# A change to a kernel

A Trainium2 kernel in raw Bass. Each change is traced through the code before it is run; then its result is given, and at the end why.

## The inputs

From the reference program:

~~~python
kernel_name = 'mk_conv_preact_d2_conv_nhwc64_r2_83c83b'
~~~

The reference program's inputs, by name, type and shape:

~~~text
x: float32 [32, 64, 32, 32]
L0_conv_qkv_w: float32 [64, 192]
L0_conv_qkv_b: float32 [192]
L0_conv_proj_w: float32 [64, 64]
L0_conv_proj_b: float32 [64]
L0_conv_meta_w1: float32 [2, 128]
L0_conv_meta_b1: float32 [128]
L0_conv_meta_w2: float32 [128, 4]
L0_conv_meta_b2: float32 [4]
L0_conv_tau: float32 [4]
L0_conv_ln1_g: float32 [64]
L0_conv_ln1_b: float32 [64]
L0_conv_ln2_g: float32 [64]
L0_conv_ln2_b: float32 [64]
L0_conv_ffn_w1: float32 [64, 256]
L0_conv_ffn_b1: float32 [256]
L0_conv_ffn_w2: float32 [256, 64]
L0_conv_ffn_b2: float32 [64]
L1_conv_conv_w: float32 [16, 64]
L1_conv_W1: float32 [448, 448]
L1_conv_b1: float32 [448]
L1_conv_W2: float32 [448, 448]
L1_conv_b2: float32 [448]
L1_conv_out_w: float32 [64, 7]
~~~

## The kernel

This version passes the check below. Parts that the changes do not touch are left out, as marked.

~~~python
from contextlib import ExitStack
import numpy as np
import concourse.bass as bass
from concourse import mybir
F32 = mybir.dt.float32
U32 = mybir.dt.uint32
ALU = mybir.AluOpType
ACT = mybir.ActivationFunctionType
X = mybir.AxisListType.X
B, C, H, W = 32, 64, 32, 32
PAIRS = B // 2
PIX = H * W
WS, SHIFT, HEADS = 8, 4, 4
DH = C // HEADS
TOK = WS * WS
UNITS = 2 * PAIRS
COLS = 512
# ... lines 18 to 20 left out
META = 128
SPAN = 2 * WS - 1
NORM_FLOOR = 1e-18
HALVES = ((0, 64), (64, 128))
# ... lines 25 to 27 left out
TOP = 6
OC = C // 10 + 1
INDIM = TOP * C + TOK
MT = INDIM // 4
OUTDIM = TOK * OC
def after(eng, sem, count, limit=None):
    if isinstance(count, int):
        if limit is not None:
            count = min(count, limit)
        if count <= 0:
            return
    eng.wait_ge(sem, count)
def there(index, limit):
    return not isinstance(index, int) or 0 <= index < limit
def build(nc, x, qkv_w, proj_w, meta_w1, meta_b1, meta_w2, meta_b2, ffn_w1, ffn_b1, ffn_w2,
          conv_w, mlp_w1, mlp_b1, mlp_w2, mlp_b2, out_w, c_vecs, c_consts, c_rel, c_mask, c_iota,
          rec_dram, bias_dram, out):
    with ExitStack() as whole:
        def sb(stack, name, shape, dt=F32):
            return stack.enter_context(nc.sbuf_tensor(name, shape, dt))
        def ps(stack, name, shape):
            return stack.enter_context(nc.psum_tensor(name, shape, F32))
        def sem(stack, name):
            return stack.enter_context(nc.semaphore(name))
# ... lines 52 to 55 left out
        ident, sum_image, spread_all, spread_even, spread_odd, spread_image = (
# ... lines 57 to 67 left out
        def gather_pieces(j):
            for wi in range(2):
                r = 16 * j + WS * wi + SHIFT
                rows = [(r, 0, WS)] if r + WS <= H else [(r, 0, H - r), (0, H - r, WS)]
# ... lines 72 to 79 left out
        def group_norm(stage, raw, dst, arrived, rstd_ps):
# ... lines 81 to 88 left out
            def sum_rows(eng, bank, src):
                for e in range(2):
                    for g in range(4):
                        at = 128 * (2 * g + e)
# ... lines 93 to 180 left out
        with ExitStack() as stage:
# ... lines 182 to 205 left out
            hid = sb(stage, "hid", [META, SPAN * SPAN])
# ... lines 207 to 209 left out
            hid_ps = ps(stage, "hid_ps", [128, COLS])
# ... lines 211 to 230 left out
            def bias_scalar(act):
# ... lines 232 to 237 left out
                for qx in range(WS):
                    first = WS - 1 - qx
                    last = act.activation(by_dy[:, :, qx], by_dist[:, :, first:first + WS], ACT.Copy)
                last.then_inc(by_dy_ready, 1)
            def bias_spread(act):
                act.wait_ge(by_dy_ready, 1)
                for qy in range(WS):
                    first = WS - 1 - qy
# ... lines 246 to 275 left out
            with nc.Block() as block:
# ... lines 277 to 285 left out
                def _(act):
                    act.preload_act_table_set(EXP_LN)
                    for dst, src in meta_loads:
                        act.dma_start(dst, src).then_inc(meta_in, 16)
# ... lines 290 to 294 left out
                def _(pool):
                    pool.memset(wv[:, :], 0.0).then_inc(zeroed, 1)
                    pool.wait_ge(zeroed, 1)
                    for dst, src in loads:
                        pool.dma_start(dst, src).then_inc(w_in, 16)
# ... lines 300 to 303 left out
                def _(dve):
                    links = [0]
                    def link(ins):
                        links[0] += 1
                        ins.then_inc(chain, 1)
                        dve.wait_ge(chain, links[0])
# ... lines 310 to 339 left out
        with ExitStack() as stage:
            s = {k: sem(stage, k) for k in (
# ... lines 342 to 362 left out
            forward_zero = sem(stage, "forward_zero")
            def rows(n):
# ... lines 365 to 380 left out
            def values(pe, p):
                if there(p, PAIRS):
                    pe.wait_ge(s["k_out"], 2 * p + 2)
                    for j in range(2):
                        for n in range(4):
                            cols = slice(128 * n, 128 * (n + 1))
# ... lines 387 to 415 left out
            def score(pe, p, q):
                if there(p, PAIRS):
# ... lines 418 to 421 left out
                    for i, m, w in WINDOWS:
                        at = slice(TOK * (4 * i + 2 * m + w), TOK * (4 * i + 2 * m + w + 1))
# ... lines 424 to 427 left out
                    last.then_inc(s["scores"], 1)
# ... lines 429 to 436 left out
            def mix(pe, p, a):
                if there(p, PAIRS):
                    pe.wait_ge(s["exped"], 8 * p + 4 * a + 4)
                    if a == 0:
                        if there(p + 1, PAIRS):
                            pe.wait_ge(s["queries"], 2 * (p + 1) + 2)
                        else:
                            pe.wait_ge(s["normed"], 2 * (p - 2) + 2)
                    else:
                        pe.wait_ge(s["heads"], 2 * p + 1)
                        if there(p + 2, PAIRS):
                            pe.wait_ge(s["q_out"], 2 * (p + 2) + 2)
                    for i, m, w in WINDOWS:
                        at = 4 * i + 2 * m + w
                        for j in range(2):
                            for hp in range(2):
                                pe.matmul(b_ps[0][rows(2 * j + hp), TOK * at:TOK * (at + 1)], vd[p % 2][:, WIN * j + at, a, hp],
                                          pt[a][2 * hp + j][:, 2 * i + m, TOK * w:TOK * (w + 1)], start=True, stop=True)
                    for j in range(2):
                        for hp in range(2):
                            last = pe.matmul(b_ps[1][rows(2 * j + hp), :], ones, pt[a][2 * hp + j][:, :, :],
                                             start=True, stop=True)
                    last.then_inc(s["mixed"], 1)
# ... lines 460 to 492 left out
            def copy_keys(act, p, a):
                if there(p, PAIRS):
                    act.wait_ge(s["k_ps"], p + 1)
                    after(act, s["keys_odd"], 2 * (p - 1) + a + 1)
                    act.activation(k_sb[a][:, :], a_ps[a][:, :], ACT.Identity, bias=bk).then_inc(s["k_out"], 1)
            def copy_queries(act, p, a):
                if there(p, PAIRS):
                    act.wait_ge(s["q_ps"], p + 1)
                    after(act, s["queries"], 2 * (p - 1) + a + 1)
                    act.activation(q_sb[a][:, :], b_ps[a][:, :], ACT.Identity, bias=bq).then_inc(s["q_out"], 1)
            def norm_log(act, p):
                if there(p, PAIRS):
                    act.wait_ge(s["norm_ps"], p + 1)
                    after(act, s["second_spread"], p)
                    act.activation(rn[:, :], n_ps[:, :], ACT.Ln, bias=eps[:, 1:2]).then_inc(s["norm_ln"], 1)
# ... lines 508 to 521 left out
            def exponent(act, p, b):
                if there(p, PAIRS):
# ... lines 524 to 526 left out
                    act.activation(pt[a][2 * hp + j][:, :, :], t_ps[:, :, :], ACT.Exp).then_inc(s["exped"], 1)
            def sum_recip(act, p, a):
                if there(p, PAIRS):
                    act.wait_ge(s["mixed"], 2 * p + a + 1)
# ... lines 531 to 534 left out
            def copy_projected(act, p, j):
                if there(p, PAIRS):
                    act.wait_ge(s["proj_ps"], p + 1)
                    after(act, s["unrolled"], 2 * (p - 1) + j + 1)
                    act.activation(cc[j][:, :], a_ps[j][:, :], ACT.Identity, bias=bp[:, 0:1]).then_inc(s["proj_out"], 1)
            def by_rows(act, p, j):
                if there(p, PAIRS):
                    act.wait_ge(s["skipped"], 2 * p + j + 1)
                    for i in range(2):
                        half = slice(TOK * 4 * i, TOK * 4 * (i + 1))
# ... lines 545 to 547 left out
            def var_log(act, p):
                if there(p, PAIRS):
                    act.wait_ge(s["var_ps"], p + 1)
                    after(act, s["rstd_ps"], p)
                    act.activation(rv[:, :], n_ps[0:C, :], ACT.Ln, bias=eps[0:C, 0:1]).then_inc(s["var_ln"], 1)
# ... lines 553 to 556 left out
            def bias_max(dve, p, b):
                if there(p, PAIRS):
                    n, hp, j = 8 * p + b, b // 2 % 2, b % 2
                    dve.wait_ge(s["scores"], n // 2 + 1)
# ... lines 561 to 564 left out
                    dve.tensor_reduce(mx[n % KEPT][:, :], sc[n % KEPT][:, :, :, :].rearrange("c m h k -> c (m h) k"),
                                      X, ALU.max).then_inc(s["row_max"], 1)
# ... lines 567 to 572 left out
            def scale_queries(dve, p, a):
                if there(p, PAIRS):
                    dve.wait_ge(s["first_spread"], p + 1)
                    after(dve, s["scores"], 4 * (p - 2) + 2 * a + 2)
                    dve.tensor_tensor(qu[p % 2][a][:, :], b_ps[a][:, :], q_sb[a][:, :], ALU.mult).then_inc(s["queries"], 1)
            def divide(dve, p, a):
                if there(p, PAIRS):
                    dve.wait_ge(s["sum_recip"], 2 * p + a + 1)
                    after(dve, s["proj_ps"], p - 1)
                    dve.tensor_tensor(ob[p % 2][a][:, :], b_ps[0][:, :], rsum[:, :], ALU.mult).then_inc(s["heads"], 1)
# ... lines 583 to 587 left out
            def square(pool, p, a, src, dst, arrived, done):
                if there(p, PAIRS):
                    pool.wait_ge(s[arrived], 2 * p + a + 1)
                    after(pool, s["norm_ps"], p)
                    pool.tensor_tensor(dst[a][:, :], src[a][:, :], src[a][:, :], ALU.mult).then_inc(s[done], 1)
            def square_projected(pool, p, j):
                if there(p, PAIRS):
                    pool.wait_ge(s["proj_out"], 2 * p + j + 1)
                    after(pool, s["var_ps"], p)
                    pool.tensor_tensor(csq[j][:, :], cc[j][:, :], cc[j][:, :], ALU.mult).then_inc(s["csq"], 1)
# ... lines 598 to 604 left out
            def skip(pool, p, j):
                if there(p, PAIRS):
                    pool.wait_ge(s["normed"], 2 * p + j + 1)
                    pool.tensor_tensor(cc[j][:, :], xu[:, 2 * p + j], cc[j][:, :], ALU.add).then_inc(s["skipped"], 1)
# ... lines 609 to 694 left out
            with nc.Block() as block:
# ... lines 696 to 709 left out
                def _(sp):
                    sp.wait_ge(forward_zero, 1)
                    for dst, src in forward_loads:
                        sp.dma_start(dst, src).then_inc(forward_in, 16)
# ... lines 714 to 719 left out
        SIDE = C + 2
        TURN = 2 * SIDE
        x1 = sb(whole, "x1", [128, PAIRS, PIX])
        iota = sb(whole, "iota", [128, TOK])
        iota_in = sem(whole, "iota_in")
        yt = flat[:, 0:PAIRS * 8 * TURN].rearrange("c (p g a n) -> c p g a n", p=PAIRS, g=8, a=2)
        with ExitStack() as stage:
            s = {k: sem(stage, "f_" + k) for k in (
# ... lines 728 to 738 left out
            x_back = [sem(stage, f"x_back{k}") for k in range(2)]
# ... lines 740 to 758 left out
            def rows(n):
                return slice(32 * n, 32 * (n + 1))
            def hidden(pe, i, k, half):
                u = 4 * i + k
                if there(u, UNITS):
# ... lines 764 to 766 left out
                    last.then_inc(s["hid_ps"], 1)
# ... lines 768 to 793 left out
            def sum_rows(pe, src):
                for e in range(2):
                    for g in range(4):
                        at = 128 * (2 * g + e)
                        last = pe.matmul(n_ps[rows(g), 0:128], group_rows, src[:, at:at + 128], start=(e == 0), stop=(e == 1))
                return last
            def pair_sum(pe, b, k):
                p = 2 * b + k
                if there(p, PAIRS):
# ... lines 803 to 811 left out
                    sum_rows(pe, x1[:, p]).then_inc(s["sum_ps"], 1)
# ... lines 813 to 817 left out
            def pair_square_sum(pe, b, k):
                p = 2 * b + k
                if there(p, PAIRS):
# ... lines 821 to 827 left out
                    for e in range(2):
                        for g in range(4):
                            at = 128 * (2 * g + e)
# ... lines 831 to 833 left out
            def gelu(act, i, k):
                u = 4 * i + k
                if there(u, UNITS):
                    after(act, s["out_ps"], u - 1)
                    for m in range(4):
                        if m % 2 == 0:
                            act.wait_ge(s["hid_ps"], 2 * u + m // 2 + 1)
                        act.activation(hs[:, u % 2, m], h_ps[m], ACT.Gelu, bias=fb1s[:, m // 2:m // 2 + 1])\
                           .then_inc(s["gelu"], 1)
            def copy_output(act, i, k):
                u = 4 * i + k
                if there(u, UNITS):
                    act.wait_ge(s["out_ps"], u + 1)
                    after(act, s["placed"], u - 7)
                    act.activation(cc[:, u % 8], c_ps[:, :], ACT.Identity, bias=fb2[:, 0:1]).then_inc(s["out"], 1)
            def rstds(act, b):
                if there(b, SETS):
# ... lines 851 to 853 left out
                    act.activation(rv[:, :], n_ps[:, :], ACT.Ln, bias=eps[:, 0:1]).then_inc(s["ln"], 1)
# ... lines 855 to 879 left out
            def place(dve, b, k):
                u = 4 * b + k
                if there(u, UNITS):
# ... lines 883 to 887 left out
                    for r0, c0, t0, t1, w0, w1 in unroll_pieces(j):
                        dst, src = (t.rearrange("c (h w) -> c h w", w=W)[:, r0:r0 + t1 - t0, c0:c0 + w1 - w0]
# ... lines 890 to 917 left out
            BATCHES = ((0, EARLY), (EARLY, PAIRS))
# ... lines 919 to 933 left out
            def turn_var(pe, b):
                first, last_pair = BATCHES[b]
# ... lines 936 to 944 left out
            def spread_pixels(pe, b):
                first, last_pair = BATCHES[b]
# ... lines 947 to 951 left out
            def turn_job(pe, j):
                p, half = j // 2, j % 2
# ... lines 954 to 967 left out
            def turn_rstds(act, b):
                first, last_pair = BATCHES[b]
                at = slice(2 * first, 2 * last_pair)
                act.wait_ge(s["turn_var"], b + 1)
                act.activation(turn_rstd[:, at], c_ps[0:W, at], ACT.Ln, bias=eps[0:W, 0:1]).then_inc(s["turn_rstd"], 1)
                act.wait_ge(s["turn_rstd"], 2 * b + 1)
                act.activation(turn_rstd[:, at], turn_rstd[:, at], ACT.Exp, scale=-0.5).then_inc(s["turn_rstd"], 1)
# ... lines 975 to 1094 left out
            with nc.Block() as block:
                @block.sync
                def _(sp):
                    for lo, hi in HALVES:
                        sp.dma_start(cw_in[lo:hi, :], conv_w).then_inc(s["w_in"], 16)
                    sp.dma_start(iota[:, :], c_iota).then_inc(iota_in, 16)
                    for p in range(PAIRS):
                        after(sp, s["placed"], 2 * p - 2)
                        for a, (lo, hi) in enumerate(HALVES):
                            sp.dma_start(xr[lo:hi, p % 2], x_pairs[a, :, p]).then_inc(x_back[p % 2], 16)
                @block.gpsimd
                def _(pool):
# ... lines 1107 to 1109 left out
                    for a, (lo, hi) in enumerate(HALVES):
                        first = SIDE * a
# ... lines 1112 to 1114 left out
                    for a, (lo, hi) in enumerate(HALVES):
                        first = SIDE * a + C
# ... lines 1117 to 1120 left out
                    for e in range(2):
                        last = pool.tensor_copy(
                            to_pixels[:, e].rearrange("w (b h x) -> w b h x", b=2, h=WS),
                            ident[0:W, 16 * e:16 * (e + 1)].rearrange("w (b x) -> w b x", b=2).unsqueeze(2)
                            .broadcast_to([W, 2, WS, WS]))
                    last.then_inc(s["zero"], 1)
                    for p in range(PAIRS):
                        pool.wait_ge(s["centred"], p + 1)
                        after(pool, s["sq_ps"], p - 1)
                        pool.tensor_tensor(square[:, p % 2], xs[:, p], xs[:, p], ALU.mult).then_inc(s["square"], 1)
                @block.vector
                def _(dve):
                    links = [0]
                    def link(ins):
                        links[0] += 1
                        ins.then_inc(s["chain"], 1)
                        dve.wait_ge(s["chain"], links[0])
                    dve.wait_ge(forward_in, 16 * len(forward_loads))
                    link(dve.tensor_reduce(fsum[:, :, 0], fw2_in[:, :, :], X, ALU.add))
                    link(dve.tensor_scalar(fsum[:, :, 1], fsum[:, :, 0], -1.0 / C, None, ALU.mult))
                    link(dve.tensor_tensor(fw2[:, :, :], fw2_in[:, :, :],
                                           fsum[:, :, 1].unsqueeze(2).broadcast_to([128, 2, C]), ALU.add))
                    dve.wait_ge(s["b2_mean"], 1)
                    link(dve.tensor_tensor(fb2[:, :], ffn_bias, c_ps[:, 0:1], ALU.subtract))
                    link(dve.tensor_tensor(fb1s[:, :], fb1[:, :], c_ps[:, 1:3], ALU.add))
                    link(dve.tensor_tensor(b12[:, :], b1, b2, ALU.add))
                    assert links[0] == FORWARD_LINKS
# ... lines 1148 to 1156 left out
                        last = pe.matmul(c_ps[:, m + 1:m + 2], fw1[:, 0, m], b1, start=True, stop=True)
                    last.then_inc(s["b2_mean"], 1)
                    for n in STEPS:
                        tensor_step(pe, n)
                    tensor_drain(pe)
                @block.scalar
                def _(act):
                    act.wait_ge(forward_in, 16 * len(forward_loads))
                    act.wait_ge(s["chain"], FORWARD_LINKS)
                    for n in range(SETS + 1):
                        scalar_step(act, n)
                    turn_rstds(act, 0)
                    for j in range(2 * EARLY):
                        take_turned(act, j)
                    turn_rstds(act, 1)
                    for j in range(2 * EARLY + 1, JOBS, 2):
                        take_turned(act, j)
        scores = sb(whole, "scores_sb", [128, PAIRS, 8, 2])
        tail_in = sem(whole, "tail_in")
        tail_zero = sem(whole, "tail_zero")
        w1 = sb(whole, "w1", [128, TOP // 2, INDIM])
        w1s = sb(whole, "w1s", [128, INDIM])
        w2 = sb(whole, "w2", [MT, 4, OUTDIM])
        mb = sb(whole, "mb", [MT, 4])
        mb2r = sb(whole, "mb2r", [128, OUTDIM])
        ow = sb(whole, "ow", [128, 128])
        PICKS = 32
        r = sb(whole, "r", [128, 2, 64, PICKS])
        st_t = sb(whole, "st_t", [128, 2, 256])
        tail_loads = [(w1[:, :, :], mlp_w1[0:TOP * C].rearrange("(s k) n -> k s n", k=2 * C)),
                      (w2[:, :, :], mlp_w2.rearrange("(m k) n -> k m n", k=MT)), (mb[:, :], mlp_b1),
                      (mb2r[:, :], mlp_b2.rearrange("(a n) -> a n", a=1).broadcast_to([128, OUTDIM]))]
        for a, (lo, hi) in enumerate(HALVES):
            tail_loads += [(w1s[lo:hi, :], mlp_w1[TOP * C:INDIM])]
# ... lines 1191 to 1201 stand in the diff
            top = sb(stage, "top", [128, 4, 8])
            tidx = sb(stage, "tidx", [128, 4, 8], U32)
            tidf = sb(stage, "tidf", [128, 4, 8])
            zeros = sb(stage, "zeros", [128, TOK])
            sel = sb(stage, "sel", [128, TOP, 4, TOK])
            picked = [sb(stage, f"picked{k}", [128, 4, 128]) for k in range(2)]
            feat = sb(stage, "feat", [128, TOP // 2, 2, 256])
            hid = sb(stage, "mlp_hid", [MT, 4, COLS])
            rec = r[:, :, :, :].rearrange("c t n x -> c (t n x)")[:, 0:4 * OUTDIM].rearrange("c (t n) -> c t n", t=4)
# ... lines 1211 to 1218 stand in the diff
                    psb[n % 2][lo:hi, 0:384].rearrange("c (s p a) -> c s p a", s=3, a=2))
            def spread_feat(copy, n, a):
                lo, hi = HALVES[a]
                src = psb[6 + n % 2][lo:hi, :].rearrange("c (m x) -> c m x", x=PICKS)[:, :, 0:4 * TOP]
                src = src.rearrange("c m (b s q a) -> c m b s q a", b=2, q=2, a=2)
                for q, (q_lo, q_hi) in enumerate(HALVES):
# ... lines 1225 to 1250 stand in the diff
                        for a, (lo, hi) in enumerate(HALVES):
                            sp.dma_start(out_pairs[a, :, p], x1[lo:hi, p]).then_inc(s["stored"], 16)
                    for p in range(PAIRS):
                        store(p)
                    sp.wait_ge(s["stored"], 32 * PAIRS)
                @block.gpsimd
                def _(pool):
                    pool.memset(ow[:, :], 0.0).then_inc(tail_zero, 1)
                    pool.memset(st_t[:, :, :], 0.0)
                    for t in range(2):
                        last = pool.memset(r[:, t], 0.0)
                    last.then_inc(tail_zero, 1)
                @block.vector
                def _(dve):
                    links = [0]
                    def link(ins):
# ... lines 1267 to 1383 stand in the diff
                            p, gp, j = 2 * n + m // 8, m % 8, m % 4
                            last = pe.matmul(psb[4 + n % 2][PICKS * j:PICKS * (j + 1), 128 * (m // 4):128 * (m // 4 + 1)],
                                             r[:, p // 8, 8 * (p % 8) + gp], yt[:, p, gp, :, 0:C], start=True, stop=True)
# ... lines 1387 to 1434 stand in the diff
    ident = np.eye(128, dtype=np.float32)
    image = (rows[:, None] // C == rows[None, :] // C).astype(np.float32)
    half, head, copy = rows // DH % 2, rows // 4 % HEADS, rows % 4
    same = (half[:, None] == rows[None, :] // C) & (head[:, None] == rows[None, :] % C // DH) & (copy[:, None] == 0)
    spreads = [same, same & (head[:, None] % 2 == 0), same & (head[:, None] % 2 == 1),
               (half[:, None] == rows[None, :] // C) & (rows[:, None] % DH == 0)]
    spreads = [a.astype(np.float32) for a in spreads]
    part = rows[0:2 * DH]
    sum_heads = ((rows[:, None] // C == part[None, :] // DH)
                 & (rows[:, None] % C // DH == part[None, :] // 4 % HEADS)).astype(np.float32)
    at = np.arange(1 - WS, WS)
    rel = -np.stack(np.meshgrid(at, at, indexing="ij"), 0).reshape(2, -1).astype(np.float32)
    rel = (np.sign(rel) * np.log1p(np.abs(rel))).astype(np.float32)
    mask = np.zeros((128, 2, 2, TOK), np.float32)
    for low in range(2):
        for m in range(2):
            for w in range(2):
                ty, tx = np.arange(TOK) // WS, np.arange(TOK) % WS
                region = 2 * (low & (ty >= WS - SHIFT)) + ((m & w) & (tx >= WS - SHIFT))
                differ = region[:, None] != region[None, :]
                mask[TOK * w:TOK * (w + 1), low, m] = np.where(differ, -100.0, 0.0)
    iota = np.tile(np.arange(TOK, dtype=np.float32), (128, 1))
    return {"c_consts": np.concatenate([ident, image, *spreads, sum_heads], axis=1), "c_rel": rel, "c_mask": mask,
            "c_iota": iota}
_L0 = ["qkv_w", "proj_w", "meta_w1", "meta_b1", "meta_w2", "meta_b2", "ffn_w1", "ffn_b1", "ffn_w2"]
_VECTORS = ["qkv_b", "proj_b", "ln1_g", "ln1_b", "ln2_g", "ln2_b", "ffn_b2", "tau"]
_L1 = ["conv_w", "W1", "b1", "W2", "b2", "out_w"]
_INS = ["x"] + [f"L0_conv_{n}" for n in _L0] + [f"L1_conv_{n}" for n in _L1]
def kernel(**inputs):
    import concourse.bacc as _bacc
    from concourse.bass_utils import run_bass_kernel_spmd as _run
    nc = _bacc.Bacc("TRN2", target_bir_lowering=False, num_devices=1)
    arrays, args = {}, []
# ... lines 1468 to 1471 left out
    vectors = np.concatenate([a.reshape(-1, C) for a in vectors.values()]).T
    vectors = np.ascontiguousarray(np.concatenate([np.tile(vectors, (2, 1)), tau_rows[:, None]], axis=1))
    given["L1_conv_b1"] = given["L1_conv_b1"].reshape(4, MT).T
# ... lines 1475 to 1480 left out
    args.append(nc.dram_tensor("rec_scratch", (512, OUTDIM), F32, kind="Internal").ap())
    args.append(nc.dram_tensor("bias_scratch", (HEADS, TOK * TOK), F32, kind="Internal").ap())
    args.append(nc.dram_tensor("out_0_dram", (B, C, H, W), F32, kind="ExternalOutput").ap())
# ... lines 1484 to 1486 left out
~~~

## The check

Each version is built for the chip and then run in the instruction-level simulator with its race detector on. The run must end, and the outputs must be finite and agree with the reference within bounds. A version can fail by a data race, a semaphore race, a deadlock, NaN or inf, wrong values, a read of memory that it has not written, or a refusal by the build. The simulator fills memory that was never written with NaN and refuses most reads of bytes that still belong to an earlier tile. The race detector takes semaphore waits and drains, with what follows from them, as order. Queue order serves between TensorE's matmuls and transposes, except in the row-tile case below; on another engine it does not order a compute instruction's write after an earlier compute instruction's read, whatever the distance. It also counts as data races, when nothing orders them, two engines on one PSUM bank and 32-partition quadrant, reads included; two matmuls from different row tiles of one tiling mode into one bank and quadrant; and two Pool instructions in which different Q7 cores both read or both write the same 16 partitions, the cores being counted from each operand's start partition. A wait on an engine's compute instruction covers its earlier compute instructions. Most reads of SBUF or PSUM bytes last written under another tensor's name are refused, padding included.

## Change 1, to the kernel above

~~~diff
--- before.py
+++ after.py
@@ -1191,11 +1191,11 @@
             tail_loads += [(ow[32 * q + OC * a:32 * q + OC * (a + 1), lo:hi], out_w) for q in range(4)]
         with ExitStack() as stage:
             s = {k: sem(stage, "t_" + k) for k in (
-                "own", "rows", "exped", "pick", "picked_t", "picked_a", "picked_b", "st_t", "st_copied", "gathered",
-                "gathered_copied", "feat_ps", "feat_a", "feat_b", "hid_ps", "hid", "rec_ps", "rec", "mixed",
+                "own", "rows", "exped", "pick", "picked_t", "picked_a", "picked_b", "st_copied", "gathered",
+                "gathered_copied", "feat_ps", "feat_a", "feat_b", "feat_c", "hid_ps", "hid", "rec_ps", "rec", "mixed",
                 "added", "stored")}
             rec_out = [sem(stage, f"rec_out{h}") for h in range(2)]
-            rec_in = [sem(stage, f"rec_in{h}") for h in range(2)]
+            rec_in = [sem(stage, f"rec_in{k}") for k in range(4)]
             e = sb(stage, "e", [128, 4, TOK])
             pr, st, cm = (sb(stage, n, [128, 4, TOK]) for n in ("pr", "st", "cm"))
             esum = sb(stage, "esum", [128, 4])
@@ -1211,8 +1211,9 @@
             grid = xs[:, 0:4]
             psb = [ps(stage, f"bank{k}", [128, COLS]) for k in range(8)]
             ROW_TILES = (0, 2, 1, 3)
-            def spread_picks(copy, n, t, half, b):
+            def spread_picks(copy, n, b):
                 lo, hi = HALVES[b]
+                t, half = n // 2, n % 2
                 return copy(
                     r[lo:hi, t, :, 2 * (TOP * b + 3 * half):2 * (TOP * b + 3 * half + 3)]
                     .rearrange("c p (s a) -> c s p a", a=2),
@@ -1225,26 +1226,30 @@
                     last = copy(feat[q_lo:q_hi, :, a, 32 * n:32 * (n + 1)].rearrange("c s (m b) -> c m b s", b=2),
                                 src[:, :, :, :, q, a])
                 return last
-            def spread_rec(eng, h, a):
-                eng.wait_ge(rec_out[h], 32)
-                rows = rec_dram[256 * a + 128 * h:256 * a + 128 * (h + 1)]
-                for q in range(4):
-                    first = 32 * q + OC * a
-                    src = rows.rearrange("(k q g) (o l) -> q o k g l", k=2, q=4, l=TOK)[q]
-                    dst = grid[first:first + OC, 2 * h:2 * h + 2].rearrange("o k (g l) -> o k g l", l=TOK)
-                    for k in range(2):
-                        eng.dma_start(dst[:, k], src[:, k]).then_inc(rec_in[h], 16)
+            MIX_BANKS = ((4, 5, 6, 7), (0, 1, 2, 3))
+            MIX_SETS = (0, 0, 1, 0, 1, 0, 1, 0)
+            def mix_bank(u, q):
+                return psb[MIX_BANKS[MIX_SETS[u]][q]]
             with nc.Block() as block:
                 @block.sync
                 def _(sp):
                     sp.wait_ge(tail_zero, 1)
                     for dst, src in tail_loads:
                         sp.dma_start(dst, src).then_inc(tail_in, 16)
-                    for i, t in enumerate(ROW_TILES):
-                        sp.wait_ge(s["rec"], i + 1)
-                        sp.dma_start(rec_dram[128 * t:128 * (t + 1), :], rec[:, t]).then_inc(rec_out[i // 2], 16)
-                        if i % 2 == 1:
-                            spread_rec(sp, i // 2, 0)
+                    for h in range(2):
+                        for i in range(2):
+                            t = ROW_TILES[2 * h + i]
+                            sp.wait_ge(s["rec"], 2 * h + i + 1)
+                            sp.dma_start(rec_dram[128 * t:128 * (t + 1), :], rec[:, t]).then_inc(rec_out[h], 16)
+                        sp.wait_ge(rec_out[h], 32)
+                        for k in range(2):
+                            for a in range(2):
+                                rows = rec_dram[256 * a + 128 * h:256 * a + 128 * (h + 1)]
+                                for q in range(4):
+                                    first = 32 * q + OC * a
+                                    src = rows.rearrange("(k q g) (o l) -> q o k g l", k=2, q=4, l=TOK)[q]
+                                    dst = grid[first:first + OC, 2 * h:2 * h + 2].rearrange("o k (g l) -> o k g l", l=TOK)
+                                    sp.dma_start(dst[:, k], src[:, k]).then_inc(rec_in[2 * h + k], 16)
                     out_pairs = out.rearrange("(a p) c h w -> a c p (h w)", a=2)
                     def store(p):
                         sp.wait_ge(s["added"], 8 * (p // 4) + p % 4 + 5)
@@ -1267,117 +1272,155 @@
                         links[0] += 1
                         ins.then_inc(s["pick"], 1)
                         dve.wait_ge(s["pick"], links[0])
-                    for b, (lo, hi) in enumerate(HALVES):
-                        last = dve.tensor_copy(scores[lo:hi], yt[lo:hi, :, :, :, C + b])
-                    last.then_inc(s["own"], 1)
+                    def own(h):
+                        for b, (lo, hi) in enumerate(HALVES):
+                            last = dve.tensor_copy(scores[lo:hi, 8 * h:8 * (h + 1)], yt[lo:hi, 8 * h:8 * (h + 1), :, :, C + b])
+                        last.then_inc(s["own"], 1)
+                    full = [128, 2, TOK]
+                    def choose(h):
+                        tiles = range(2 * h, 2 * h + 2)
+                        at = slice(2 * h, 2 * h + 2)
+                        dve.wait_ge(s["exped"], h + 1)
+                        link(dve.tensor_reduce(esum[:, at], e[:, at, :], X, ALU.add))
+                        link(dve.reciprocal(esum[:, at], esum[:, at]))
+                        link(dve.tensor_tensor(pr[:, at, :], e[:, at, :], esum[:, at].unsqueeze(2).broadcast_to(full), ALU.mult))
+                        for t in tiles:
+                            last = dve.max(top[:, t], pr[:, t])
+                        link(last)
+                        for t in tiles:
+                            last = dve.max_index(tidx[:, t], top[:, t], pr[:, t])
+                        link(last)
+                        link(dve.tensor_copy(tidf[:, at, :], tidx[:, at, :]))
+                    def weigh(h):
+                        tiles = range(2 * h, 2 * h + 2)
+                        at = slice(2 * h, 2 * h + 2)
+                        for k in range(TOP):
+                            last = dve.tensor_tensor(sel[:, k, at], iota[:, :].unsqueeze(1).broadcast_to(full),
+                                                     tidf[:, at, k:k + 1].broadcast_to(full), ALU.is_equal)
+                        link(last)
+                        link(dve.tensor_reduce(st[:, at, :].rearrange("c t l -> c (t l)"),
+                                               sel[:, :, at, :].rearrange("c k t l -> c (t l) k"), X, ALU.add))
+                        for t in tiles:
+                            last = dve.tensor_tensor_scan(cm[:, t], st[:, t], zeros[:, :], 0.0, ALU.add, ALU.add)
+                        link(last)
+                        link(dve.tensor_tensor(cm[:, at, :], cm[:, at, :], st[:, at, :], ALU.mult))
+                        link(dve.tensor_tensor(st[:, at, :], st[:, at, :], pr[:, at, :], ALU.subtract))
+                        link(dve.tensor_tensor(st[:, at, :], st[:, at, :], pr[:, at, :], ALU.add))
+                        for k in range(TOP):
+                            last = dve.scalar_tensor_tensor(sel[:, k, at].rearrange("c t l -> c (t l)"),
+                                                            cm[:, at, :].rearrange("c t l -> c (t l)"), float(k + 1),
+                                                            st[:, at, :].rearrange("c t l -> c (t l)"),
+                                                            ALU.is_equal, ALU.mult)
+                        link(last)
+                    def take_picks(h):
+                        dve.wait_ge(tail_zero, 2)
+                        for n in range(2 * h, 2 * h + 2):
+                            dve.wait_ge(s["picked_t"], n + 1)
+                            spread_picks(dve.tensor_copy, n, 0).then_inc(s["picked_a"], 1)
+                        for b, (lo, hi) in enumerate(HALVES):
+                            last = dve.tensor_copy(
+                                st_t[lo:hi].rearrange("c a (n b) -> c a n b", b=2)[:, :, 64 * h:64 * (h + 1), b],
+                                psb[1][lo:hi, 384:512].rearrange("c (n a) -> c a n", a=2))
+                        last.then_inc(s["st_copied"], 1)
+                    def take_feat(n):
+                        dve.wait_ge(s["feat_ps"], n + 1)
+                        spread_feat(dve.tensor_copy, n, 0).then_inc(s["feat_c"], 1)
+                    def take_rec(h):
+                        dve.wait_ge(tail_in, 16 * len(tail_loads))
+                        for i in range(2):
+                            dve.wait_ge(s["rec_ps"], 2 * h + i + 1)
+                            dve.tensor_tensor(rec[:, ROW_TILES[2 * h + i]], psb[i][:, 0:OUTDIM], mb2r[:, :], ALU.add)\
+                               .then_inc(s["rec"], 1)
+                    def add(u):
+                        k, half = u // 2, u % 2
+                        dve.wait_ge(s["mixed"], u + 1)
+                        for q in range(4):
+                            v = x1[:, 4 * k + q, COLS * half:COLS * (half + 1)]
+                            dve.tensor_tensor(v, v, mix_bank(u, q)[:, :], ALU.add).then_inc(s["added"], 1)
+                    own(0)
+                    own(1)
                     dve.memset(zeros[:, :], 0.0)
                     dve.wait_ge(iota_in, 16)
-                    dve.wait_ge(s["exped"], 2)
-                    full = [128, 4, TOK]
-                    link(dve.tensor_reduce(esum[:, :], e[:, :, :], X, ALU.add))
-                    link(dve.reciprocal(esum[:, :], esum[:, :]))
-                    link(dve.tensor_tensor(pr[:, :, :], e[:, :, :], esum[:, :].unsqueeze(2).broadcast_to(full), ALU.mult))
-                    for t in range(4):
-                        last = dve.max(top[:, t], pr[:, t])
-                    link(last)
-                    for t in range(4):
-                        last = dve.max_index(tidx[:, t], top[:, t], pr[:, t])
-                    link(last)
-                    link(dve.tensor_copy(tidf[:, :, :], tidx[:, :, :]))
-                    for k in range(TOP):
-                        last = dve.tensor_tensor(sel[:, k], iota[:, :].unsqueeze(1).broadcast_to(full),
-                                                 tidf[:, :, k:k + 1].broadcast_to(full), ALU.is_equal)
-                    link(last)
-                    link(dve.tensor_reduce(st[:, :, :].rearrange("c t l -> c (t l)"),
-                                           sel[:, :, :, :].rearrange("c k t l -> c (t l) k"), X, ALU.add))
-                    for t in range(4):
-                        last = dve.tensor_tensor_scan(cm[:, t], st[:, t], zeros[:, :], 0.0, ALU.add, ALU.add)
-                    link(last)
-                    link(dve.tensor_tensor(cm[:, :, :], cm[:, :, :], st[:, :, :], ALU.mult))
-                    link(dve.tensor_tensor(st[:, :, :], st[:, :, :], pr[:, :, :], ALU.subtract))
-                    link(dve.tensor_tensor(st[:, :, :], st[:, :, :], pr[:, :, :], ALU.add))
-                    for k in range(TOP):
-                        last = dve.scalar_tensor_tensor(sel[:, k].rearrange("c t l -> c (t l)"),
-                                                        cm[:, :, :].rearrange("c t l -> c (t l)"), float(k + 1),
-                                                        st[:, :, :].rearrange("c t l -> c (t l)"),
-                                                        ALU.is_equal, ALU.mult)
-                    link(last)
+                    choose(0)
+                    weigh(0)
                     assert links[0] == N_PICK
-                    dve.wait_ge(tail_zero, 2)
-                    for n in range(4):
-                        dve.wait_ge(s["picked_t"], n + 1)
-                        spread_picks(dve.tensor_copy, n, n // 2, n % 2, 0).then_inc(s["picked_a"], 1)
-                    dve.wait_ge(s["st_t"], 1)
-                    for b, (lo, hi) in enumerate(HALVES):
-                        last = dve.tensor_copy(st_t[lo:hi].rearrange("c a (n b) -> c a n b", b=2)[:, :, :, b],
-                                               psb[2][lo:hi, 0:256].rearrange("c (n a) -> c a n", a=2))
-                    last.then_inc(s["st_copied"], 1)
-                    for n in range(8):
-                        dve.wait_ge(s["feat_ps"], n + 1)
-                        spread_feat(dve.tensor_copy, n, 0).then_inc(s["feat_a"], 1)
-                    dve.wait_ge(tail_in, 16 * len(tail_loads))
-                    for i, t in enumerate(ROW_TILES):
-                        dve.wait_ge(s["rec_ps"], i + 1)
-                        dve.tensor_tensor(rec[:, t], psb[4 + i][:, 0:OUTDIM], mb2r[:, :], ALU.add).then_inc(s["rec"], 1)
-                    for k in range(4):
-                        for half in range(2):
-                            dve.wait_ge(s["mixed"], 2 * k + half + 1)
-                            for q in range(4):
-                                v = x1[:, 4 * k + q, COLS * half:COLS * (half + 1)]
-                                dve.tensor_tensor(v, v, psb[2 * q + half][:, :], ALU.add).then_inc(s["added"], 1)
+                    choose(1)
+                    take_picks(0)
+                    weigh(1)
+                    assert links[0] == 2 * N_PICK
+                    take_picks(1)
+                    take_feat(4)
+                    take_rec(0)
+                    for n in range(5, 8):
+                        take_feat(n)
+                    add(0)
+                    take_rec(1)
+                    for u in range(1, 8):
+                        add(u)
                 @block.scalar
                 def _(act):
                     def copy(dst, src):
                         return act.activation(dst, src, ACT.Copy)
+                    def take_picks(h):
+                        act.wait_ge(tail_zero, 2)
+                        for n in range(2 * h, 2 * h + 2):
+                            act.wait_ge(s["picked_t"], n + 1)
+                            spread_picks(copy, n, 1).then_inc(s["picked_b"], 1)
+                    def take_gathered(n):
+                        act.wait_ge(s["gathered"], n + 1)
+                        after(act, s["feat_ps"], n - 1)
+                        copy(picked[n % 2][:, :, :], psb[4 + n % 2][:, :].rearrange("c (m k) -> c m k", m=4))\
+                            .then_inc(s["gathered_copied"], 1)
+                    def take_feat(n):
+                        act.wait_ge(s["feat_ps"], n + 1)
+                        if n < 4:
+                            spread_feat(copy, n, 0).then_inc(s["feat_a"], 1)
+                        spread_feat(copy, n, 1).then_inc(s["feat_b"], 1)
+                    def activate(h):
+                        for m in range(4):
+                            act.wait_ge(s["hid_ps"], 4 * h + m + 1)
+                            act.activation(hid[:, m].rearrange("c (a h n) -> c a h n", a=2, h=2)[:, :, h],
+                                           psb[2 + m % 2][0:MT, 0:256].rearrange("c (a n) -> c a n", a=2),
+                                           ACT.Relu, bias=mb[:, m:m + 1]).then_inc(s["hid"], 1)
                     act.preload_act_table_set(EXP_LN)
                     for t in range(2):
                         act.wait_ge(s["rows"], t + 1)
                         act.activation(e[:, 2 * t:2 * t + 2], psb[t][:, 0:128].rearrange("c (b l) -> c b l", b=2),
                                        ACT.Exp).then_inc(s["exped"], 1)
-                    act.wait_ge(tail_zero, 2)
-                    for n in range(4):
-                        act.wait_ge(s["picked_t"], n + 1)
-                        spread_picks(copy, n, n // 2, n % 2, 1).then_inc(s["picked_b"], 1)
-                    def spread(n):
-                        act.wait_ge(s["feat_ps"], n + 1)
-                        spread_feat(copy, n, 1).then_inc(s["feat_b"], 1)
-                    for n in range(8):
-                        act.wait_ge(s["gathered"], n + 1)
-                        after(act, s["feat_ps"], n - 1)
-                        copy(picked[n % 2][:, :, :], psb[4 + n % 2][:, :].rearrange("c (m k) -> c m k", m=4))\
-                            .then_inc(s["gathered_copied"], 1)
-                        if n >= 1:
-                            spread(n - 1)
-                    spread(7)
+                    take_picks(0)
+                    take_gathered(0)
+                    for n in range(1, 4):
+                        take_gathered(n)
+                        take_feat(n - 1)
+                    take_feat(3)
+                    take_picks(1)
                     act.wait_ge(tail_in, 16 * len(tail_loads))
-                    for m in range(4):
-                        act.wait_ge(s["hid_ps"], m + 1)
-                        act.activation(hid[:, m], psb[m][0:MT, :], ACT.Relu, bias=mb[:, m:m + 1]).then_inc(s["hid"], 1)
-                    for h in range(2):
-                        spread_rec(act, h, 1)
+                    activate(0)
+                    take_gathered(4)
+                    for n in range(5, 8):
+                        take_gathered(n)
+                        take_feat(n - 1)
+                    take_feat(7)
+                    activate(1)
                 @block.tensor
                 def _(pe):
-                    pe.wait_ge(s["own"], 1)
-                    for t in range(2):
-                        pe.transpose(psb[t][:, 0:128], scores[:, 8 * t:8 * t + 8].rearrange("c p g a -> c (p g a)"),
-                                     ident).then_inc(s["rows"], 1)
-                    pe.wait_ge(s["pick"], N_PICK)
-                    pe.wait_ge(s["exped"], 2)
-                    for n in range(4):
-                        t, half = n // 2, n % 2
-                        after(pe, s["picked_a"], n - 1)
-                        after(pe, s["picked_b"], n - 1)
-                        for k in range(3):
-                            last = pe.transpose(psb[n % 2][:, 128 * k:128 * (k + 1)],
-                                                sel[:, 3 * half + k, 2 * t:2 * t + 2].rearrange("c b l -> c (b l)"),
-                                                ident)
-                        last.then_inc(s["picked_t"], 1)
-                    for t in range(2):
-                        last = pe.transpose(psb[2][:, 128 * t:128 * (t + 1)],
-                                            st[:, 2 * t:2 * t + 2].rearrange("c b l -> c (b l)"), ident)
-                    last.then_inc(s["st_t"], 1)
-                    pe.wait_ge(s["picked_a"], 4)
-                    pe.wait_ge(s["picked_b"], 4)
+                    def turn_picks(h):
+                        pe.wait_ge(s["pick"], N_PICK * (h + 1))
+                        pe.wait_ge(s["exped"], 2)
+                        for n in range(2 * h, 2 * h + 2):
+                            if h == 1:
+                                pe.wait_ge(s["picked_a"], n - 1)
+                                pe.wait_ge(s["picked_b"], n - 1)
+                                pe.wait_ge(s["st_copied"], 1)
+                            half = n % 2
+                            for k in range(3):
+                                last = pe.transpose(psb[n % 2][:, 128 * k:128 * (k + 1)],
+                                                    sel[:, 3 * half + k, 2 * h:2 * h + 2].rearrange("c b l -> c (b l)"),
+                                                    ident)
+                            if half == 1:
+                                last = pe.transpose(psb[1][:, 384:512],
+                                                    st[:, 2 * h:2 * h + 2].rearrange("c b l -> c (b l)"), ident)
+                            last.then_inc(s["picked_t"], 1)
                     def gather(n):
                         after(pe, s["gathered_copied"], n - 1)
                         for m in range(16):
@@ -1387,48 +1430,90 @@
                         last.then_inc(s["gathered"], 1)
                     def turn_back(n):
                         pe.wait_ge(s["gathered_copied"], n + 1)
-                        after(pe, s["feat_a"], n - 1)
                         after(pe, s["feat_b"], n - 1)
+                        if n < 6:
+                            after(pe, s["feat_a"], n - 1)
+                        else:
+                            pe.wait_ge(s["feat_c"], n - 5)
                         for m in range(4):
                             last = pe.transpose(psb[6 + n % 2][:, 128 * m:128 * (m + 1)], picked[n % 2][:, m], ident)
                         last.then_inc(s["feat_ps"], 1)
-                    gather(0)
-                    for n in range(1, 8):
-                        gather(n)
-                        turn_back(n - 1)
-                    turn_back(7)
-                    pe.wait_ge(s["feat_a"], 8)
-                    pe.wait_ge(s["feat_b"], 8)
-                    pe.wait_ge(s["st_copied"], 1)
-                    pe.wait_ge(tail_in, 16 * len(tail_loads))
-                    for m in range(4):
-                        cols = slice(MT * m, MT * (m + 1))
-                        for k in range(TOP // 2):
-                            pe.matmul(psb[m][0:MT, :], w1[:, k, cols], feat[:, k].rearrange("c a n -> c (a n)"),
-                                      start=(k == 0), stop=False)
-                        pe.matmul(psb[m][0:MT, :], w1s[:, cols], st_t[:, :, :].rearrange("c a n -> c (a n)"),
-                                  start=False, stop=True).then_inc(s["hid_ps"], 1)
-                    pe.wait_ge(s["hid"], 4)
-                    for i, t in enumerate(ROW_TILES):
+                    def first_layer(h):
+                        pe.wait_ge(s["feat_b"], 4 * (h + 1))
+                        pe.wait_ge(s[("feat_a", "feat_c")[h]], 4)
+                        pe.wait_ge(s["st_copied"], h + 1)
+                        pe.wait_ge(tail_in, 16 * len(tail_loads))
                         for m in range(4):
-                            last = pe.matmul(psb[4 + i][:, 0:OUTDIM], hid[:, m, 128 * t:128 * (t + 1)], w2[:, m],
-                                             start=(m == 0), stop=(m == 3))
-                        last.then_inc(s["rec_ps"], 1)
-                    def mix(k, half):
-                        after(pe, s["added"], 8 * (k - 1) + 4 * (half + 1))
+                            cols = slice(MT * m, MT * (m + 1))
+                            after(pe, s["hid"], 4 * h + m - 1)
+                            bank = psb[2 + m % 2][0:MT, 0:256]
+                            for k in range(TOP // 2):
+                                pe.matmul(bank, w1[:, k, cols], feat[:, k, :, 128 * h:128 * (h + 1)],
+                                          start=(k == 0), stop=False)
+                            pe.matmul(bank, w1s[:, cols], st_t[:, :, 128 * h:128 * (h + 1)],
+                                      start=False, stop=True).then_inc(s["hid_ps"], 1)
+                    def second_layer(h):
+                        pe.wait_ge(s["hid"], 4 * (h + 1))
+                        pe.wait_ge(s["picked_a"], 4)
+                        pe.wait_ge(s["picked_b"], 4)
+                        pe.wait_ge(s["st_copied"], 2)
+                        after(pe, s["rec"], 2 * h)
+                        for i in range(2):
+                            t = ROW_TILES[2 * h + i]
+                            for m in range(4):
+                                last = pe.matmul(psb[i][:, 0:OUTDIM], hid[:, m, 128 * t:128 * (t + 1)], w2[:, m],
+                                                 start=(m == 0), stop=(m == 3))
+                            last.then_inc(s["rec_ps"], 1)
+                    def mix(u):
+                        k, half = u // 2, u % 2
+                        pe.wait_ge(rec_in[k], 128)
+                        before = [v for v in range(u) if MIX_SETS[v] == MIX_SETS[u]]
+                        if before:
+                            pe.wait_ge(s["added"], 4 * (before[-1] + 1))
+                        elif MIX_SETS[u] == 0:
+                            pe.wait_ge(s["gathered_copied"], 8)
+                            pe.wait_ge(s["feat_b"], 8)
+                            pe.wait_ge(s["feat_c"], 4)
+                        else:
+                            pe.wait_ge(s["rec"], len(ROW_TILES))
+                            pe.wait_ge(s["hid"], 8)
                         for y in range(2):
                             for q in range(4):
                                 rows = slice(32 * q, 32 * q + 2 * OC)
                                 blk = grid[rows, k].rearrange("o (y x h w) -> o y h x w", y=4, x=4, h=8)[:, 2 * half + y]
-                                last = pe.matmul(psb[2 * q + half][:, 256 * y:256 * (y + 1)], ow[rows, :], blk,
+                                last = pe.matmul(mix_bank(u, q)[:, 256 * y:256 * (y + 1)], ow[rows, :], blk,
                                                  start=True, stop=True)
                         last.then_inc(s["mixed"], 1)
-                    pe.wait_ge(s["rec"], len(ROW_TILES))
-                    for k in range(4):
-                        if k % 2 == 0:
-                            pe.wait_ge(rec_in[k // 2], 256)
-                        for half in range(2):
-                            mix(k, half)
+                    for t in range(2):
+                        pe.wait_ge(s["own"], t + 1)
+                        pe.transpose(psb[t][:, 0:128], scores[:, 8 * t:8 * t + 8].rearrange("c p g a -> c (p g a)"),
+                                     ident).then_inc(s["rows"], 1)
+                    turn_picks(0)
+                    pe.wait_ge(s["picked_a"], 2)
+                    pe.wait_ge(s["picked_b"], 2)
+                    gather(0)
+                    for n in range(1, 4):
+                        gather(n)
+                        turn_back(n - 1)
+                    turn_back(3)
+                    turn_picks(1)
+                    first_layer(0)
+                    pe.wait_ge(s["picked_a"], 4)
+                    pe.wait_ge(s["picked_b"], 4)
+                    gather(4)
+                    gather(5)
+                    turn_back(4)
+                    second_layer(0)
+                    gather(6)
+                    turn_back(5)
+                    gather(7)
+                    turn_back(6)
+                    turn_back(7)
+                    first_layer(1)
+                    mix(0)
+                    second_layer(1)
+                    for u in range(1, 8):
+                        mix(u)
 N_PICK = 13
 def shape_constants():
     rows = np.arange(128)
~~~

### Trace

1. The hunks, in order.
- Semaphores: `st_t` dropped, `feat_c` added, `rec_in` grows from 2 to 4.
- `spread_picks` derives `t, half` from `n`.
- `spread_rec` removed; SP issues all `grid` loads; `mix_bank` chooses banks 4-7 or 0-3 by `MIX_SETS`.
- Vector: work split by half `h`; the `st_t` copy now reads `psb[1][lo:hi, 384:512]`; `take_rec` reads `psb[0]`, `psb[1]`.
- Scalar: `take_feat` does both halves for n<4; `activate(h)` reads `psb[2 + m % 2]`.
- Tensor: `turn_picks(h)` also transposes `st` into bank 1; `first_layer` in banks 2, 3; `second_layer` in banks 0, 1; new order of calls.

2. Counts. `choose` makes 6 links (reduce, reciprocal, mult, max, max_index, copy), `weigh` makes 7. The sum is 13 = `N_PICK`; after `choose(1)` 19, after `weigh(1)` 26. Both asserts hold. `rec_in[2h+k]` receives 2×4 DMAs of 16 = 128, which `mix` waits for in full. `rec_out[h]` receives 32. `picked_a` and `picked_b` reach 4, `feat_a` 4, `feat_c` 4, `feat_b` 8, `added` 32.

3. Can the new order deadlock? Tensor `turn_picks(0)` needs `pick` 13, given after `weigh(0)`. `gather(0)` needs `picked_a` 2 from Vector `take_picks(0)`, which follows `choose(1)` and needs only `exped` 2, `tail_zero` 2 and `picked_t`. `turn_picks(1)` needs `pick` 26 and `st_copied` 1, both ahead of Vector `take_picks(1)`. `first_layer(0)` at m=2 needs `hid` 1 from `activate(0)`, which Scalar reaches after `take_picks(1)`. `second_layer(0)` needs `hid` 4, `st_copied` 2; Vector `take_feat(4)` needs `feat_ps` 5 from `turn_back(4)`, issued earlier. `turn_back(6)` needs `feat_c` 1 and `feat_b` 5; Scalar `take_feat(4)` follows `take_gathered(5)`. `mix(0)` needs `rec_in[0]`, from `take_rec(0)`. Vector `add(0)` precedes `take_rec(1)`, as `mix(0)` precedes `second_layer(1)`. `mix(2)` needs `rec` 4 and `hid` 8, both reachable. No cycle appears.

4. Bank 1 in `take_picks(0)`: do Vector and Scalar meet on a quadrant? `spread_picks` with b=0 reads partitions 0:64 on Vector, with b=1 partitions 64:128 on Scalar, so those two are in different quadrants. The new lines follow on Vector: `for b, (lo, hi) in enumerate(HALVES)` copies from `psb[1][lo:hi, 384:512]`. With b=1 that is a Vector read of bank 1, partitions 64:128, quadrants 2 and 3. Scalar reads `psb[n % 2][lo:hi, 0:384]` at n=1, b=1: bank 1, partitions 64:128. Before the change this copy read `psb[2]`, which Scalar did not touch at that time.

5. What orders those two reads? Vector, before its copy, has waited on `iota_in`, `exped` 2, `pick` up to 19, `tail_zero` 2 and `picked_t` 2. `exped` 2 covers Scalar's two Exp activations, which precede Scalar's `take_picks(0)`. `picked_t` 2 comes from Tensor in `turn_picks(0)`, which for h=0 waits on no `picked_b`. Vector has no wait on `picked_b` anywhere. In the other direction, Scalar before its n=1 copy has waited on `rows`, `tail_zero` 2 and `picked_t` 2; it has no wait on `st_copied` or `picked_a`. Both engines are released by the same `picked_t` 2. The columns differ, 0:384 against 384:512, but the check counts two engines on one bank and quadrant, reads included. The Trainium skill, page "PSUM — Partial Sum Buffer", states that a ScalarE read beside a VectorE read collides on one bank and quadrant even at disjoint columns. The pair is unordered on every schedule, and it repeats at h=1, n=3.

6. Is anything met earlier? Tensor writes `psb[1][:, 0:128]` at t=1 after `own` 2 while Scalar's Exp reads `psb[0]`: different banks. `turn_picks(0)` overwrites banks 0 and 1 after `exped` 2. In `turn_picks(0)`, n=1 writes bank 1 while n=0's readers use bank 0, and `picked_t` 2 is attached to the `st` transpose, the last write to bank 1. `choose(0)` reads `e[:, 0:2]` after `exped` 1 while Scalar writes `e[:, 2:4]`, disjoint SBUF bytes. The `zeros` memset is followed by several `link` waits before the scan. These earlier places are ordered.

7. New operands. `sel[:, k, at]` is [128, 2, 64], matching `full`. The reduce source `sel[:, :, at, :]` merges `(t l)`: strides 64 and 1, contiguous over 128 elements. The `st_t` view gives [64, 2, 64] and the source `c (n a) -> c a n` over 128 columns gives [64, 2, 64]; column 128t+2n'+a of old bank 2 maps to n = 64h+n'. The matmul output `[0:MT, 0:256]` with MT = (384+64)/4 = 112 takes a moving operand [128, 2, 128] of 256 elements. `hid` is written at column 256a+128h+n; `ROW_TILES` (0, 2) for h=0 read columns 0:128 and 256:384, exactly the h=0 parts, and (1, 3) the h=1 parts. Each Vector instruction has at most one PSUM input. No tensor grows.

8. Banks 0, 1 later. `turn_picks(1)` at n=2 waits `picked_a` 1, `picked_b` 1, `st_copied` 1; n=3 waits `picked_a` 2, `picked_b` 2, `st_copied` 1. `weigh(1)` writes `sel[:, k, 2:4]` and `st[:, 2:4]`, apart from what `turn_picks(0)` read. `second_layer(0)` waits `picked_a` 4, `picked_b` 4, `st_copied` 2; `second_layer(1)` waits `rec` 2. Each rewrite follows its readers.

9. Banks 2, 3. m=2 waits `hid` 1 (m=0's Relu, bank 2); h=1, m=0 waits `hid` 3 (h=0, m=2, bank 2). Each group opens with `start=(k == 0)` alone in its bank.

10. Banks 6, 7. `turn_back(5)` waits `feat_b` 4 and `feat_a` 4 for n=3; `turn_back(6)` waits `feat_c` 1 and `feat_b` 5 for n=4. For n≥4 Vector reads a=0 and Scalar a=1, separate quadrants.

11. `rec` aliases `r`: 4×448 = 1792 elements, inside `r[:, 0]` of 2048. `take_rec(0)` follows `rec_ps`, issued after gathers 0-3, which read `r[:, 0]`; gathers 4-7 read p = 8..15, `r[:, 1]`. The early write lands on bytes already consumed.

12. Mix and stores. `mix(1)` waits `added` 4, `mix(3)` 8, `mix(4)` 12 (v=2), `mix(7)` 24 (v=5); each q has its own bank, so row tiles stay apart. `mix(0)` waits for the last readers of banks 4-7. `store(p)` waits 8(p//4)+p%4+5, still the half=1 add, since u keeps its order. Some of the earlier uses of `xs` behind `grid` are left out.

13. Weighing. Steps 2, 3 and 7 show no build refusal or deadlock, and steps 8-12 close on printed waits. The fault of steps 4-5 is certain as an unordered pair: Vector's `st_t` copy from `psb[1][64:128, 384:512]` against Scalar's `spread_picks(copy, 1, 1)` on bank 1, quadrants 2 and 3. It arises in the first `take_picks`, before any later place. The forecast is a data race reported as a PSUM bank conflict.

Verdict before the run: it fails with a data race (chance of passing: 4 in 100).

### Result

The version failed with a data race.

~~~text
PsumBankConflict: PSUM bank conflict (core 0): DVE READ(bank1) and the earlier Activation READ(bank1) both use PSUM bank 1, partitions 64-95, and nothing orders them: the earlier instruction is Activation instruction #924 and engine DVE is only synchronized with Activation instructions through #922.
Prior Instruction I-10763 : ACT Activation wait:S[t_picked_t]>=2 out=[dt.float32@r_set+262162:[[4096, 64], [2, 3], [32, 64], [1, 2]]] in=[dt.float32@bank1_set+32768:[[512, 64], [1, 384]], 0, 1, 0] func=ActivationFunctionType.Copy  update:S[t_picked_b]++1
Current Instruction I-10657 : DVE TensorCopy out=[dt.float32@st_t_set+32769:[[512, 64], [256, 2], [2, 64]]] in=[dt.float32@bank1_set+33152:[[512, 64], [1, 2], [2, 64]]]  update:S[t_st_copied]++1
~~~

## Trying a fix

Steps 4-5 found it: the message's DVE READ is the `st_t` copy, and Activation #924, updating `t_picked_b`, is `spread_picks(copy, 1, 1)`, beyond #922. A repair can put the Vector read after `picked_b` 2, and 4 at h=1.

~~~diff
--- before.py
+++ after.py
@@ -1318,4 +1318,5 @@
                             dve.wait_ge(s["picked_t"], n + 1)
                             spread_picks(dve.tensor_copy, n, 0).then_inc(s["picked_a"], 1)
+                        dve.wait_ge(s["picked_b"], 2 * h + 2)
                         for b, (lo, hi) in enumerate(HALVES):
                             last = dve.tensor_copy(
~~~

`picked_b` 2 and then 4 count Scalar's last read of bank 1 in each half, so both `st_t` copies follow it. Scalar's `take_picks` waits for no `st_copied`, and Vector gives `picked_a` before the new wait, so no cycle forms; Tensor already orders the second round behind `st_copied` 1. The remaining risk is a later fault that this stop hid, likely in left-out lines; the printed waits on the other banks hold. Chance of passing: 88 in 100.

The patched version passed the check.

The run confirms that ordering Vector's `st_t` copies after `picked_b` removes the conflict in the simulator; the patched version was not run on a chip. The patch cures the fault with slightly more order than needed. The b=0 copy, in quadrants 0 and 1, now waits too and gives up its overlap with Scalar's last copy. A wait between the b=0 and b=1 copies would spare it. The change itself stays whole.

## Why change 1 failed

The deciding rule is in the check's text and in the Trainium skill, page "PSUM — Partial Sum Buffer": two engines may not use one bank and quadrant at the same time, reads included; the page adds that disjoint columns do not help. Before the change this copy read `psb[2]`, which Scalar read only after `hid_ps`, itself behind `st_copied` 1.

On a chip (not run), that page has overlapping reads raising `PSUM_COLLISION` and mostly returning wrong data, so the harm is likely real whenever the two copies overlap.

The trace in hindsight. Steps 4 and 5 decided it, and they hold: step 4 found the shared quadrants and step 5 the missing order. Step 12 left some earlier uses of `xs` behind `grid` unseen; the patched version keeps those SP loads and passes the check, which settles that doubt for the simulator. The trace named no second fault, and the run shows none. The repeat at h=1, n=3 is the same fault, and the patch removes it as well, with `picked_b` 4.

To carry over. When a change packs a result into spare columns of a PSUM bank that two engines already read by partition halves, list the engine and quadrants of each access, reads and writes alike. Where both engines use one quadrant, something must order the two accesses, such as a semaphore wait or what follows from one; otherwise, give each half to the engine that already uses its quadrants.
